# A change to a kernel

A Trainium2 kernel in raw Bass. Each change is traced through the code before it is run; then its result is given, and at the end why.

## The inputs

From the reference program:

~~~python
kernel_name = 'mk_hybrid_d1_jaxref_r8_a5a37f'
~~~

The reference program's inputs, by name, type and shape:

~~~text
L0_attn_a_x: float32 [4, 1024, 128]
L0_attn_a_cos: float32 [256, 128]
L0_attn_a_sin: float32 [256, 128]
L0_attn_a_Wq: float32 [128, 1024]
L0_attn_a_Wk: float32 [128, 3072]
L0_attn_a_Wv: float32 [128, 3072]
L0_attn_a_Wb: float32 [128, 24]
L0_attn_a_Wa: float32 [128, 8]
L0_attn_a_A_log: float32 [8]
L0_attn_a_dt_bias: float32 [8]
L0_attn_a_conv_q: float32 [1024, 4]
L0_attn_a_conv_k: float32 [3072, 4]
L0_attn_a_conv_v: float32 [3072, 4]
L0_attn_a_Wg: float32 [128, 1024]
L0_attn_a_rms_weight: float32 [128]
L0_attn_a_Wo: float32 [1024, 128]
L0_attn_b_ln_g: float32 [128]
L0_attn_b_ln_b: float32 [128]
L0_attn_b_Wx: float32 [128, 128]
L0_attn_b_Ww: float32 [128, 128]
L0_attn_b_bw: float32 [128]
L0_attn_b_Wk: float32 [128, 128]
L0_attn_b_Wv: float32 [128, 128]
L0_attn_b_Wr: float32 [128, 128]
L0_attn_b_Wo: float32 [128, 128]
L0_ffn_router_W: float32 [128, 15]
L0_ffn_router_b: float32 [15]
L0_ffn_sW1: float32 [128, 128]
L0_ffn_sb1: float32 [128]
L0_ffn_sW2: float32 [128, 128]
L0_ffn_sb2: float32 [128]
L0_ffn_eW1: float32 [15, 128, 128]
L0_ffn_eb1: float32 [15, 128]
L0_ffn_eW2: float32 [15, 128, 128]
L0_ffn_eb2: float32 [15, 128]
~~~

## The kernel

This version passes the check below. Parts that the changes do not touch are left out, as marked.

~~~python
import math
from contextlib import ExitStack
import numpy as np
import concourse.bass as bass
from concourse import mybir
F32 = mybir.dt.float32
BF16 = mybir.dt.bfloat16
ALU = mybir.AluOpType
ACT = mybir.ActivationFunctionType
AX = mybir.AxisListType
B, T, D = 4, 1024, 128
NTOK = B * T
NH, NHH, TAPS = 8, 3, 4
# ... lines 14 to 21 left out
TILE = 512
NT = NTOK // TILE
E_N, TOPK = 15, 3
# ... lines 25 to 58 left out
def need(eng, sem, n):
    if n >= 0:
        eng.wait_ge(sem, n + 1)
def prologue(nc, g, fetch):
    NC = T // TC
    QB = NTOK // 128 // B
    with ExitStack() as ctx:
        new_sem = semaphores(nc, ctx)
        sb = lambda n, s: ctx.enter_context(nc.sbuf_tensor("p_" + n, s, F32))
# ... lines 68 to 77 left out
        DEEP = 4
        gm = sb("gm", [128, DEEP, NC, TC])
        ex = g.ex
        pair = [ctx.enter_context(nc.psum_tensor(f"p_pair{i}", [128, 2, TILE], F32)) for i in range(2)]
# ... lines 82 to 89 left out
        raw_mm, x_ev, hat_mm, xn_ev, ga_mm = (sem(n) for n in ("raw_mm", "x_ready", "hat_mm", "xn_ready", "ga_mm"))
# ... lines 91 to 100 left out
        def _(sp):
            src = d["x"].rearrange("b t d -> (b t) d").rearrange("(j p) d -> p j d", p=128)
            sp.dma_start(g.ident[:, :], d["c_ident"]).then_inc(ld_id, 16)
# ... lines 104 to 134 left out
        def _(pe):
            def turn(dst, src, q, sem):
                for a in range(2):
                    for k in range(4):
                        last = nc.tensor.transpose(dst[:, a, 128 * k:128 * k + 128], src[:, QB * q + 4 * a + k, :], g.ident[:, :])
# ... lines 140 to 144 left out
            def hat(q):
                pe.wait_ge(hat_ev, q + 1)
                need(pe, xn_ev, 2 * q - 1)
                turn(HAT, xh, q, hat_mm)
            def gates(q):
                pe.wait_ge(xn_ev, 2 * q + 2)
# ... lines 151 to 161 left out
            gates(0)
            hat(2)
            gates(1)
            gates(2)
            hat(3)
            gates(3)
# ... lines 168 to 172 left out
            for h in range(NH):
                pe.wait_ge(gm_ev, h + 1)
                need(pe, ex_ev, h - 2)
                for a in range(2):
                    last = nc.tensor.matmul(GE[h % 2][:, a, :], after_bd[:, :], gm[:, h % DEEP, 16 * a:16 * (a + 1), :], start=True, stop=True)
                last.then_inc(ge_mm, 1)
        @block.scalar
        def _(act):
            def keep_x(q):
                for a in range(2):
                    act.wait_ge(raw_mm, 2 * q + a + 1)
                    nc.scalar.activation(g.xT[:, q, TILE * a:TILE * (a + 1)], RAW[:, a, :], ACT.Copy).then_inc(x_ev, 1)
            def square(q):
                act.wait_ge(cent_ev, q + 1)
                for j in range(QB * q, QB * (q + 1)):
                    last = nc.scalar.activation(sq[:, j, :], xh[:, j, :], ACT.Square, accum_out=var[:, j:j + 1])
                last.then_inc(sq_ev, 1)
            def keep_xn(q):
                for a in range(2):
                    act.wait_ge(hat_mm, 2 * q + a + 1)
                    nc.scalar.activation(g.xn[:, q, PAD + TILE * a:PAD + TILE * (a + 1)], HAT[:, a, :], ACT.Copy).then_inc(xn_ev, 1)
            for q in range(B):
                square(q)
                keep_x(q)
                if q >= 2:
                    keep_xn(q - 2)
            keep_xn(B - 2)
            keep_xn(B - 1)
            act.wait_ge(min_ev, 1)
            nc.scalar.activation(e[:, :, :], e[:, :, :], ACT.Exp).then_inc(e_ev, 1)
            act.wait_ge(w_in, 16 * 7)
            nc.scalar.activation(small[:, 2, :], small[:, 1, :], ACT.Exp).then_inc(al_ev, 1)
# ... lines 205 to 211 left out
            nc.scalar.activation(gx[:, :, :], GD[:, :, :], ACT.Exp).then_inc(gx_ev, 1)
            for h in range(NH):
                act.wait_ge(ge_mm, h + 1)
                nc.scalar.activation(ex[:, h, :], GE[h % 2][:, :, :].rearrange("p a x -> p (a x)"), ACT.Exp).then_inc(ex_ev, 1)
# ... lines 216 to 232 left out
        def _(dve):
# ... lines 234 to 265 left out
            bias = small[:, 0, :].unsqueeze(2).broadcast_to([128, NH, NC])
            nc.vector.tensor_tensor(z[:, :, :], GA[:, :, NHH * NH:32].rearrange("p c h -> p h c"), bias, ALU.add).then_inc(z_ev, 1)
# ... lines 268 to 291 left out
            def sums(h):
                if h == NH:
                    return
                need(dve, ge_mm, h - DEEP)
                nc.vector.tensor_tensor(gm[:, h % DEEP, :, :], gt[:, h, :].unsqueeze(2).broadcast_to([128, NC, TC]), upto, ALU.mult).then_inc(gm_ev, 1)
            dve.wait_ge(gt_ev, 1)
            for h in range(DEEP - 1):
                sums(h)
            for h in range(NH):
# ... lines 301 to 303 left out
                if h + DEEP - 1 < NH:
                    sums(h + DEEP - 1)
def delta_attention(nc, g):
# ... lines 307 to 313 left out
    with ExitStack() as ctx:
        new_sem = semaphores(nc, ctx)
        sb = lambda n, s, dt=F32: ctx.enter_context(nc.sbuf_tensor(n, s, dt))
# ... lines 317 to 354 left out
        S, Sg = two("S", [128, B, 128]), sb("Sg", [128, B, 128])
# ... lines 356 to 361 left out
        PP, TG = [pb(f"PP{i}", [128, TILE]) for i in range(2)], pb("TG", [128, U, 128])
        ZW, RA, RB, SD = pb("ZW", [128, U, 64]), pb("RA", [128, B, 128]), pb("RB", [128, B, 128]), pb("SD", [128, TILE])
# ... lines 364 to 901 left out
        def _(pe):
# ... lines 903 to 994 left out
            def ktr(N, hf):
# ... lines 996 to 1004 left out
                for u in units_of(hf):
                    last = nc.tensor.transpose(TG[:, u, :], kq[N % 2][:, u, :], g.ident[:, :])
# ... lines 1007 to 1011 left out
                    need(pe, ap_ev[hf], N - 1)
                else:
                    need(pe, kr_ev[hf], N)
                    need(pe, ksum_ev[hf], N)
                for u in units_of(hf):
                    last = mm(gram_bank(N, hf)[0:R, u % HU, :], kq[N % 2][:, u, 0:R], kq[N % 2][:, u, :], start=True, stop=True)
                last.then_inc(gram_mm[hf], 1)
            def vtr(N, hf):
                if not live(N):
                    return
                need(pe, vsilu_ev, N)
                need(pe, ap_ev[hf], last_of(N + BACK - 1))
                need(pe, vr_ev[hf], N - 1)
                for u in units_of(hf):
                    last = nc.tensor.transpose(TG[0:R, u, :], vt[:, u, :], g.ident[:, :])
                last.then_inc(vtr_mm[hf], 1)
            def zm(N):
                if not live(N):
                    return
                pe.wait_ge(ld_da[N % 2], 3 * uses(N))
                need(pe, yev_ev, N - 1)
                for u in range(U):
                    last = mm(ZW[0:64, u, :], apkB[N % 2][:, u, :], Dd[N % 2][:, u, :], start=True, stop=True)
                last.then_inc(zm_mm, 1)
            def wm(N):
                if not live(N):
                    return
                need(pe, zev_ev, N)
                pe.wait_ge(ld_y[N % 2], 3 * uses(N))
                for u in range(U):
                    last = mm(ZW[0:64, u, :], Zt[:, u, :], Yf[N % 2][:, u, BLK:R], start=True, stop=True)
                last.then_inc(wm_mm, 1)
            def m3(N):
                if not live(N):
                    return
                need(pe, w12_ev, N)
                for u in range(U):
                    last = mm(ZW[0:32, u, 32:64], Zt[:, u, 0:32], Yf[N % 2][:, u, 64:96], start=True, stop=True)
                last.then_inc(m3_mm, 1)
            def ot(N):
                if not live(N):
                    return
                need(pe, osb_ev, N)
                for cc in range(NCC):
                    last = nc.tensor.transpose(ot_ps[:, cc * 128:(cc + 1) * 128], osb[:, cc, :], g.ident[:, :])
                last.then_inc(ot_mm, 1)
            def out(N):
                if not live(N):
                    return
                need(pe, og_ev, N)
                mm(SD[:, 0:256], wo[N // KSTEPS % 2][:, :], og[:, :], start=True, stop=True).then_inc(out_mm, 1)
            for f in range(NF):
                r, c = f - BACK - 1, f - BACK
                v_tile(c, 0)
                v_tile(c, 1)
                ktr(f - 1, 1)
                ks(r, 0)
                ktr(f - 1, 0)
                zm(c)
                ot(r - 1)
                w_(r, 0)
                v_tile(c, 2)
                out(r - 1)
                gate_tile(c)
                sr(r, 0)
                k_tile(f, 1)
                o_(r, 0)
                k_tile(f, 0)
                wm(c)
                ks(r, 1)
                gram(f - 1, 0)
                k_tile(f, 2)
                w_(r, 1)
                gram(f - 1, 1)
                k_tile(f, 3)
                o_(r, 1)
                m3(c)
                vtr(c, 1)
                vtr(c, 0)
                sr(r, 1)
# ... lines 1092 to 1097 stand in the diff
        sb = lambda n, s: ctx.enter_context(nc.sbuf_tensor(tag + n, s, F32))
        pb = lambda n: ctx.enter_context(nc.psum_tensor(tag + n, [128, TILE], F32))
        sem = lambda n: new_sem(tag + n)
        per_e = lambda n: [sem(f"{n}{e}") for e in range(NE)]
        w1, w2 = sb("w1", [128, NE, 128]), sb("w2", [128, NE, 128])
        b1, b2 = sb("b1", [128, NE]), sb("b2", [NE, 128])
        rw, rb = sb("rw", [128, E_N]), sb("rb", [128, E_N])
        rows = sb("rows", [128, 2, 4, 128])
        sq = sb("sq", [128, 4, 128])
        nm, var, rs = (sb(n, [128, 2, 4]) for n in ("nm", "var", "rs"))
        mhalf = sb("mhalf", [128, 4])
        xo = sb("xo", [128, 2, 4, 128])
        lg = sb("lg", [128, 4, NE])
        mx, den = sb("mx", [128, 4]), sb("den", [128, 4])
        p20, m20 = sb("p20", [128, 4, 20]), sb("m20", [128, 4, 20])
        top = sb("top", [128, 4, 8])
        held = sb("held", [128, 2])
# ... lines 1115 to 1121 stand in the diff
        py = [pb(f"py{i}") for i in range(2)]
        pl, pt, pr = pb("pl"), pb("pt"), pb("pr")
        turn_bank = lambda n: (py[1] if n == 1 else pr)[:, :].rearrange("p (a d) -> p a d", a=4)
        rows_mm, sum_ev, mean_ev, cent_ev, sq_ev, ve_ev, rs_ev, hat_ev, hat_mm, xn_ev, mhalf_ev = (
            sem(n) for n in ("rows_mm", "row_sum", "row_mean", "centred", "squared", "var_eps", "root", "normed", "hat_mm", "xn_ready", "mhalf"))
        st_mm, st_ev, stored = sem("store_mm"), sem("store_rows"), [sem(f"stored{i}") for i in range(2)]
        h_mm, relu, hs_ev, y_mm = (per_e(n) for n in ("h_mm", "relu", "scaled_h", "y_mm"))
        lg_mm, bias_ev, mx_ev, sub_ev, exp_ev, den_ev, rden_ev, p_ev, top_ev, topf_ev, m_ev, cw_ev, ct_mm, ct_ev, acc_ev = (
            sem(n) for n in ("logit_mm", "biased", "max_ready", "sub_ready", "exp_ready", "den_ready", "rden_ready", "p_ready",
                             "top_ready", "top3_ready", "match_ready", "cw_ready", "ct_mm", "cwt_ready", "acc_ready"))
        zeroed, router_in, w1_in, w2_in, gates_out = (sem(n) for n in ("zeroed", "router_in", "w1_in", "w2_in", "gates_out"))
        gates_in = [[sem(f"gates_in{p}_{k}") for k in range(len(GROUPS))] for p in range(2)]
        block = ctx.enter_context(nc.Block())
        d = g.dram
        x_of = lambda i: g.xT[:, i // 2, TILE * (i % 2):TILE * (i % 2 + 1)]
        xn_of = lambda i: g.xn[:, i // 2, PAD + TILE * (i % 2):PAD + TILE * (i % 2 + 1)]
        @block.sync
        def _(sp):
            sp.dma_start(rw[:, :], d["router_W"], allow_slow_non_contiguous=True).then_inc(router_in, 16)
            sp.dma_start(rb[:, :], d["router_b"].partition_broadcast(128)).then_inc(router_in, 16)
            sp.dma_start(w1[:, 0:E_N, :], d["eW1"].rearrange("e d h -> d e h")).then_inc(w1_in, 16)
            sp.dma_start(w1[:, E_N, :], d["sW1"]).then_inc(w1_in, 16)
            sp.dma_start(b1[:, 0:E_N], d["eb1"].rearrange("e h -> h e"), allow_slow_non_contiguous=True).then_inc(w1_in, 16)
            sp.dma_start(b1[:, E_N:NE], d["sb1"].unsqueeze(1), allow_slow_non_contiguous=True).then_inc(w1_in, 16)
            sp.dma_start(w2[:, 0:E_N, :], d["eW2"].rearrange("e d h -> d e h")).then_inc(w2_in, 16)
            sp.dma_start(w2[:, E_N, :], d["sW2"]).then_inc(w2_in, 16)
            sp.dma_start(b2[0:E_N, :], d["eb2"]).then_inc(w2_in, 16)
            sp.dma_start(b2[E_N:NE, :], d["sb2"].unsqueeze(0)).then_inc(w2_in, 16)
            for n in range(NT):
                sp.wait_ge(ct_ev, n + 1)
                sp.dma_start(gates_d[n % 2], cwt[n % 2][0:E_N, :]).then_inc(gates_out, 16)
                sp.wait_ge(gates_out, 16 * (n + 1))
                need(sp, hs_ev[E_N - 1], n - 2)
                for k, (a, b) in enumerate(GROUPS):
                    sp.dma_start(gates[n % 2][:, a:b, :], gates_d[n % 2, a:b].partition_broadcast(128)).then_inc(gates_in[n % 2][k], 16)
        @block.tensor
        def _(pe):
            mm = nc.tensor.matmul
            def rows_of(n):
                if n >= NT:
                    return
                if n > 1:
                    pe.wait_ge(xn_ev, n)
                for a in range(4):
                    end = nc.tensor.transpose(turn_bank(n)[:, a, :], x_of(n)[:, a * 128:(a + 1) * 128], g.ident[:, :])
                end.then_inc(rows_mm, 1)
            def hat(n):
                if n >= NT:
                    return
                pe.wait_ge(hat_ev, n + 1)
                for a in range(4):
                    end = nc.tensor.transpose(turn_bank(n)[:, a, :], rows[:, n % 2, a, :], g.ident[:, :])
                end.then_inc(hat_mm, 1)
            def r_lg(n):
                if n == 0:
                    pe.wait_ge(router_in, 32)
                pe.wait_ge(xn_ev, n + 1)
                need(pe, bias_ev, n - 1)
                for a in range(4):
                    end = mm(pt[:, a * NE:a * NE + E_N], xn_of(n)[:, a * 128:(a + 1) * 128], rw[:, :], start=True, stop=True)
                end.then_inc(lg_mm, 1)
            def store_turn(n):
                pe.wait_ge(acc_ev, n + 1)
                pe.wait_ge(xn_ev, min(n + 3, NT))
                need(pe, st_ev, n - 1)
                for a in range(4):
                    end = nc.tensor.transpose(turn_bank(0)[:, a, :], x_of(n)[:, a * 128:(a + 1) * 128], g.ident[:, :])
                end.then_inc(st_mm, 1)
            def r_ct(n):
                pe.wait_ge(cw_ev, n + 1)
                need(pe, ct_ev, n - 1)
                for a in range(4):
                    end = nc.tensor.transpose(pl[0:NE, a * 128:(a + 1) * 128], cw[:, a, :], g.ident[:, :])
# ... lines 1195 to 1201 stand in the diff
                if e >= WIDE:
                    pe.wait_ge(relu[e - WIDE], n + 1)
                else:
                    need(pe, relu[NE + e - WIDE], n - 1)
                mm(ph[(n * NE + e) % WIDE][:, :], w1[:, e, :], xn_of(n), start=True, stop=True).then_inc(h_mm[e], 1)
            rows_of(0)
            rows_of(1)
            hat(0)
# ... lines 1210 to 1225 stand in the diff
                        rows_of(n + 2)
                    if e == 11:
                        hat(n + 2)
                    if n + 1 < NT:
                        if e == 0:
                            r_lg(n + 1)
                        if e == 7:
                            r_ct(n + 1)
                    if last and n and e == 14:
                        store_turn(n - 1)
            if last:
                store_turn(NT - 1)
        @block.scalar
        def _(act):
            def square(n):
                if n >= NT:
                    return
                act.wait_ge(cent_ev, n + 1)
                need(act, sq_ev, n - 1)
                for a in range(4):
                    end = nc.scalar.activation(sq[:, a, :], rows[:, n % 2, a, :], ACT.Square, accum_out=var[:, n % 2, a:a + 1])
                end.then_inc(sq_ev, 1)
            def keep_xn(n):
                if n >= NT:
                    return
                act.wait_ge(hat_mm, n + 1)
                nc.scalar.activation(xn_of(n).rearrange("p (a d) -> p a d", a=4), turn_bank(n), ACT.Copy).then_inc(xn_ev, 1)
            def keep_out(n):
                act.wait_ge(st_mm, n + 1)
                if n >= 2:
                    act.wait_ge(stored[n % 2], 16 * (n // 2))
                nc.scalar.activation(xo[:, n % 2, :, :], turn_bank(0), ACT.Copy).then_inc(st_ev, 1)
                act.wait_ge(st_ev, n + 1)
                dst = d["out"].rearrange("b t d -> (b t) d")[TILE * n:TILE * (n + 1), :].rearrange("(a p) d -> p a d", p=128)
                nc.scalar.dma_start(dst, xo[:, n % 2, :, :]).then_inc(stored[n % 2], 16)
# ... lines 1261 to 1266 stand in the diff
            keep_xn(1)
            r_exp(0)
            act.wait_ge(w1_in, 64)
# ... lines 1270 to 1290 stand in the diff
        @block.gpsimd
        def _(pool):
            nc.gpsimd.memset(mhalf[:, :], -0.5).then_inc(mhalf_ev, 1)
            pool.wait_ge(mhalf_ev, 1)
            for n in range(NT):
                pool.wait_ge(ve_ev, n + 1)
                need(pool, hat_ev, n - 2)
                nc.gpsimd.tensor_tensor(rs[:, n % 2, :], var[:, n % 2, :], mhalf[:, :], ALU.pow).then_inc(rs_ev, 1)
        @block.vector
        def _(dve):
            spread = lambda t, n: t[:, n % 2, :].unsqueeze(2).broadcast_to([128, 4, 128])
            def centre(n):
                if n >= NT:
                    return
                dve.wait_ge(rows_mm, n + 1)
                need(dve, mean_ev, n - 2)
                nc.vector.tensor_reduce(nm[:, n % 2, :], turn_bank(n), AX.X, ALU.add).then_inc(sum_ev, 1)
                dve.wait_ge(sum_ev, n + 1)
                nc.vector.tensor_scalar(nm[:, n % 2, :], nm[:, n % 2, :], -1.0 / D, None, ALU.mult).then_inc(mean_ev, 1)
                dve.wait_ge(mean_ev, n + 1)
                need(dve, hat_mm, n - 2)
                nc.vector.tensor_tensor(rows[:, n % 2, :, :], turn_bank(n), spread(nm, n), ALU.add).then_inc(cent_ev, 1)
            def var_eps(n):
                if n >= NT:
                    return
                dve.wait_ge(sq_ev, n + 1)
                nc.vector.tensor_scalar(var[:, n % 2, :], var[:, n % 2, :], 1.0 / D, 1e-5, ALU.mult, ALU.add).then_inc(ve_ev, 1)
            def norm(n):
                if n >= NT:
                    return
                dve.wait_ge(rs_ev, n + 1)
                nc.vector.tensor_tensor(rows[:, n % 2, :, :], rows[:, n % 2, :, :], spread(rs, n), ALU.mult).then_inc(hat_ev, 1)
            def r_sub(n):
                dve.wait_ge(lg_mm, n + 1)
                if n == 0:
                    dve.wait_ge(router_in, 32)
                need(dve, p_ev, n - 1)
                v = lg[:, :, 0:E_N]
                nc.vector.tensor_tensor(v, pt[:, 0:4 * NE].rearrange("p (a e) -> p a e", e=NE)[:, :, 0:E_N], rb[:, :].unsqueeze(1).broadcast_to([128, 4, E_N]), ALU.add).then_inc(bias_ev, 1)
                dve.wait_ge(bias_ev, n + 1)
                nc.vector.tensor_reduce(mx[:, :], v, AX.X, ALU.max).then_inc(mx_ev, 1)
                dve.wait_ge(mx_ev, n + 1)
                nc.vector.tensor_tensor(v, v, mx[:, :].unsqueeze(2).broadcast_to([128, 4, E_N]), ALU.subtract).then_inc(sub_ev, 1)
            def r_top(n):
                dve.wait_ge(exp_ev, n + 1)
                nc.vector.tensor_reduce(den[:, :], lg[:, :, 0:E_N], AX.X, ALU.add).then_inc(den_ev, 1)
                dve.wait_ge(den_ev, n + 1)
                nc.vector.reciprocal(den[:, :], den[:, :]).then_inc(rden_ev, 1)
                dve.wait_ge(rden_ev, n + 1)
                nc.vector.tensor_tensor(p20[:, :, 0:E_N], lg[:, :, 0:E_N], den[:, :].unsqueeze(2).broadcast_to([128, 4, E_N]), ALU.mult).then_inc(p_ev, 1)
                dve.wait_ge(p_ev, n + 1)
                nc.vector.memset(held[:, 0:1], 0.0)
                for a in range(4):
                    end = nc.vector.max(top[:, a, :], p20[:, a, :])
                end.then_inc(top_ev, 1)
                dve.wait_ge(top_ev, n + 1)
                nc.vector.memset(top[:, :, TOPK:8], -1.0).then_inc(topf_ev, 1)
                dve.wait_ge(topf_ev, n + 1)
                nc.vector.memset(held[:, 1:2], 0.0)
                for a in range(4):
                    end = nc.vector.match_replace(m20[:, a, :], top[:, a, :], p20[:, a, :], -2.0)
                end.then_inc(m_ev, 1)
                dve.wait_ge(m_ev, n + 1)
                need(dve, ct_mm, n - 1)
                nc.vector.scalar_tensor_tensor(cw[:, :, 0:E_N], m20[:, :, 0:E_N], -1.5, p20[:, :, 0:E_N], ALU.is_lt, ALU.mult).then_inc(cw_ev, 1)
            def r_cwt(n):
                dve.wait_ge(ct_mm, n + 1)
                need(dve, y_mm[0], n - 2)
                if n >= 2:
                    dve.wait_ge(gates_out, 16 * (n - 1))
                nc.vector.tensor_copy(cwt[n % 2][:, :], pl[0:NE, :]).then_inc(ct_ev, 1)
            nc.vector.memset(p20[:, :, :], -1.0)
            nc.vector.memset(cw[:, :, :], 1.0).then_inc(zeroed, 1)
            dve.wait_ge(zeroed, 1)
            centre(0)
            centre(1)
            var_eps(0)
            norm(0)
            var_eps(1)
            norm(1)
            r_sub(0)
            r_top(0)
            def add(n):
                dve.wait_ge(y_mm[NE - 1], n + 1)
                nc.vector.tensor_tensor(x_of(n), py[n % 2][:, :], x_of(n), ALU.add).then_inc(acc_ev, 1)
            r_cwt(0)
            for n in range(NT):
                for e in range(NE):
                    if n and e == 2:
                        add(n - 1)
                    dve.wait_ge(relu[e], n + 1)
                    if e >= DEEP:
                        dve.wait_ge(y_mm[e - DEEP], n + 1)
                    else:
                        need(dve, y_mm[NE + e - DEEP], n - 1)
# ... lines 1386 to 1394 stand in the diff
                        var_eps(n + 2)
                    if e == 10:
                        norm(n + 2)
                    if n + 1 < NT:
                        if e == 2:
                            r_sub(n + 1)
                        if e == 5:
                            r_top(n + 1)
                        if e == 8:
                            r_cwt(n + 1)
            add(NT - 1)
def decay_attention(nc, g):
    NG = NTOK // 128
    NGB = NG // B
    LV = 7
    MASKED, W = 7, 64
    with ExitStack() as ctx:
        new_sem = semaphores(nc, ctx)
        sb = lambda n, s: ctx.enter_context(nc.sbuf_tensor("b_" + n, s, F32))
        sem = lambda n: new_sem("b_" + n)
        w = sb("w", [128, 6, 128])
        bw, neg_bw = sb("bw", [128, 1]), sb("neg_bw", [128, 1])
        gain = sb("gain", [128, 2])
        masks = sb("masks", [128, MASKED, W])
        bmask = sb("bmask", [128, 128])
        F, rF, kB = (sb(n, [128, NTOK]) for n in ("F", "rF", "kB"))
        V = sb("V", [128, NG, 128])
        Pc = sb("Pc", [128, NG, 2, W])
        loaded, gain_in = sem("loaded"), sem("gain_in")
        d = g.dram
        loads = [(w[:, i, :], d["b_" + n]) for i, n in enumerate(("Wx", "Ww", "Wk", "Wv", "Wr", "Wo"))] + [
            (bw[:, :], d["b_bw"].unsqueeze(1)), (masks[:, :, :].rearrange("p a b -> p (a b)"), d["c_bmasks"]), (bmask[:, :], d["c_bdiag"])]
        def fetch(sp):
            sp.dma_start(gain[:, 0:1], d["b_ln_g"].unsqueeze(1)).then_inc(gain_in, 16)
            sp.dma_start(gain[:, 1:2], d["b_ln_b"].unsqueeze(1)).then_inc(gain_in, 16)
            for dst, src in loads:
                sp.dma_start(dst, src).then_inc(loaded, 16)
        rows, sq = sb("rows", [128, 2, 4, 128]), sb("sq", [128, 4, 128])
        nm, var, rs = (sb(n, [128, 2, 4]) for n in ("nm", "var", "rs"))
        mhalf = sb("mhalf", [128, 4])
        P = sb("P", [128, NG, 2, 128])
        kBr = sb("kBr", [128, NG, 128])
        z1 = sb("z1", [128, 2, TILE])
        S = sb("S", [128, 2, B, 128])
        uS = sb("uS", [128, 2, B, 128])
        oT = sb("oT", [128, 2, B, 128])
        pair = [ctx.enter_context(nc.psum_tensor(f"b_pair{i}", [128, 2, TILE], F32)) for i in range(4)]
        bank = [pair[i // 2][:, i % 2, :] for i in range(8)]
        mm = nc.tensor.matmul
        zx, zx_ev, z_mm, f_ev, k_mm, k_ev, r_mm, r_ev, v_mm, v_ev, nb_ev = (
            sem(n) for n in ("zx", "zx_ready", "z_mm", "f_ready", "k_mm", "k_ready", "r_mm", "r_ready", "v_mm", "v_ready", "neg_bias"))
        p_mm, p_ev, far_ev, up_ev, t_ev, cleared, spread_ev = (
            sem(n) for n in ("p_mm", "p_ready", "far_ready", "up_ready", "rk_updated", "p_cleared", "p_spread"))
        kt_mm, kt_ev, u_mm, u_ev, s_ev, a_mm, o_ev, y_mm, y_ev, z_ev = (
            sem(n) for n in ("kt_mm", "kt_ready", "u_mm", "u_ready", "s_ready", "a_mm", "o_ready", "y_mm", "y_ready", "s_zero"))
        NEAR = MASKED * B
        FAR = [(l, b) for l in range(MASKED, LV + 1) for b in range(B)]
        NP = NEAR + len(FAR)
        pair_of = lambda n: 3 if n < 2 * B else n % 4
        before = {n: max((m for m in range(n) if pair_of(m) == pair_of(n)), default=None) for n in range(NP)}
        far_no = {key: NEAR + i for i, key in enumerate(FAR)}
        rows_mm, sum_ev, mean_ev, cent_ev, sq_ev, ve_ev, rs_ev, hat_ev, hat_mm, xn_ev, mhalf_ev = (
            sem(n) for n in ("rows_mm", "row_sum", "row_mean", "centred", "squared", "var_eps", "root", "normed", "hat_mm", "xn_ready", "mhalf"))
        turned, hatted = (bank[i].rearrange("p (a d) -> p a d", a=4) for i in (4, 5))
        x_of = lambda i: g.xT[:, i // 2, TILE * (i % 2):TILE * (i % 2 + 1)]
        xn_of = lambda i: g.xn[:, i // 2, PAD + TILE * (i % 2):PAD + TILE * (i % 2 + 1)]
        block = ctx.enter_context(nc.Block())
        @block.sync
        def _(sp):
            fetch(sp)
        def steps():
            for i in range(NT):
                yield "tile", i
                for l in range(2):
                    b, odd = divmod(i - 2 - l, 2)
                    if not odd and 0 <= b < B - 1:
                        yield "near", (l, b)
            yield "near", (0, B - 1)
            yield "near", (1, B - 1)
            for l in range(2, LV + 1):
# ... lines 1475 to 1483 left out
        def _(pe):
            def rows_of(i):
                if i >= NT:
                    return
                need(pe, cent_ev, i - 1)
                for a in range(4):
                    last = nc.tensor.transpose(turned[:, a, :], x_of(i)[:, a * 128:(a + 1) * 128], g.ident[:, :])
                last.then_inc(rows_mm, 1)
            def hat(i):
                if i >= NT:
                    return
                pe.wait_ge(hat_ev, i + 1)
                need(pe, xn_ev, i - 1)
                for a in range(4):
                    last = nc.tensor.transpose(hatted[:, a, :], rows[:, i % 2, a, :], g.ident[:, :])
                last.then_inc(hat_mm, 1)
            def tile(i):
                x = xn_of(i)
                rows_of(i + 2)
                pe.wait_ge(xn_ev, i + 1)
# ... lines 1504 to 1516 left out
            def pair_free(n):
                m = before[n]
                if m is None:
                    if pair_of(n) < 3:
                        for ev in (k_ev, r_ev, f_ev, v_ev, xn_ev, cent_ev):
                            pe.wait_ge(ev, NT)
# ... lines 1523 to 1569 left out
            for q in range(NG // 4):
                need(pe, kt_ev, q - 2)
                for a in range(4):
                    i = 4 * q + a
                    last = nc.tensor.transpose(bank[q % 2][:, a * 128:(a + 1) * 128], kB[:, i * 128:(i + 1) * 128], g.ident[:, :])
# ... lines 1575 to 1606 left out
        def _(act):
            def square(i):
                if i >= NT:
                    return
                act.wait_ge(cent_ev, i + 1)
                need(act, sq_ev, i - 1)
                for a in range(4):
                    last = nc.scalar.activation(sq[:, a, :], rows[:, i % 2, a, :], ACT.Square, accum_out=var[:, i % 2, a:a + 1])
                last.then_inc(sq_ev, 1)
            def keep_xn(i):
                if i >= NT:
                    return
                act.wait_ge(hat_mm, i + 1)
                nc.scalar.activation(xn_of(i), bank[5], ACT.Identity, scale=gain[:, 0:1], bias=gain[:, 1:2]).then_inc(xn_ev, 1)
            def tile(i):
# ... lines 1622 to 1625 left out
                nc.scalar.activation(rF[:, TILE * i:TILE * (i + 1)], bank[2], ACT.Sigmoid).then_inc(r_ev, 1)
                keep_xn(i + 1)
                act.wait_ge(z_mm, i + 1)
                nc.scalar.activation(F[:, TILE * i:TILE * (i + 1)], bank[0], ACT.Sigmoid, scale=-1.0, bias=neg_bw[:, :]).then_inc(f_ev, 1)
                square(i + 2)
# ... lines 1631 to 1645 left out
            square(0)
            square(1)
            act.wait_ge(gain_in, 32)
            keep_xn(0)
            act.wait_ge(nb_ev, 1)
            for i in range(NT):
                tile(i)
            act.wait_ge(cleared, NT)
# ... lines 1654 to 1665 left out
        def _(pool):
            nc.gpsimd.memset(mhalf[:, :], -0.5).then_inc(mhalf_ev, 1)
            pool.wait_ge(mhalf_ev, 1)
            for i in range(NT):
# ... lines 1670 to 1674 left out
        def _(dve):
            EPS = 1e-5
            spread = lambda t, i: t[:, i % 2, :].unsqueeze(2).broadcast_to([128, 4, 128])
            def centre(i):
                if i >= NT:
# ... lines 1680 to 1687 left out
            def var_eps(i):
                if i >= NT:
# ... lines 1690 to 1692 left out
            def norm(i):
                if i >= NT:
# ... lines 1695 to 1697 left out
            def tile(i):
# ... lines 1699 to 1702 left out
                nc.vector.tensor_copy(kB[:, TILE * i:TILE * (i + 1)], bank[1]).then_inc(k_ev, 1)
# ... lines 1704 to 1716 left out
            def merge(l, b):
# ... lines 1718 to 1723 left out
                hs = 1 << (l - 1)
                v = lambda t: t[:, s0:s1].rearrange("p (n two h) -> p n two h", two=2, h=hs)
                fv, rv, kv = v(F), v(rF), v(kB)
                sh = [128, T // (2 * hs), hs]
                mid, end = fv[:, :, 0, hs - 1:hs].broadcast_to(sh), fv[:, :, 1, hs - 1:hs].broadcast_to(sh)
# ... lines 1729 to 1773 left out
def build(nc, dram, phases="abcd"):
    with ExitStack() as ctx:
        sb = lambda n, s, dt=F32: ctx.enter_context(nc.sbuf_tensor(n, s, dt))
# ... lines 1777 to 1780 left out
        g.ident = sb("ident", [128, 128])
# ... lines 1782 to 1810 left out
~~~

## The check

Each version is built for the chip and then run in the instruction-level simulator with its race detector on. The run must end, and the outputs must be finite and agree with the reference within bounds. A version can fail by a data race, a semaphore race, a deadlock, NaN or inf, wrong values, a read of memory that it has not written, or a refusal by the build. The simulator fills memory that was never written with NaN and refuses most reads of bytes that still belong to an earlier tile. The race detector takes semaphore waits and drains, with what follows from them, as order. Queue order serves between TensorE's matmuls and transposes, except in the row-tile case below; on another engine it does not order a compute instruction's write after an earlier compute instruction's read, whatever the distance. It also counts as data races, when nothing orders them, two engines on one PSUM bank and 32-partition quadrant, reads included; two matmuls from different row tiles of one tiling mode into one bank and quadrant; and two Pool instructions in which different Q7 cores both read or both write the same 16 partitions, the cores being counted from each operand's start partition. A wait on an engine's compute instruction covers its earlier compute instructions. Most reads of SBUF or PSUM bytes last written under another tensor's name are refused, padding included.

## Change 1, to the kernel above

~~~diff
--- before.py
+++ after.py
@@ -1092,6 +1092,7 @@
 def normed_mixture(nc, g, tag, last=False):
     NE = E_N + 1
     DEEP = 4
+    LEAD = E_N + 1
     GROUPS = [(0, 4), (4, 8), (8, 12), (12, E_N)]
     with ExitStack() as ctx:
         new_sem = semaphores(nc, ctx)
@@ -1115,7 +1116,8 @@
         cw = sb("cw", [128, 4, NE])
         cwt = [sb(f"cwt{i}", [NE, TILE]) for i in range(2)]
         gates = [sb(f"gates{i}", [128, E_N, TILE]) for i in range(2)]
-        hr, hs = sb("hr", [128, DEEP, TILE]), sb("hs", [128, DEEP, TILE])
+        hr, hs = sb("hr", [128, NE, TILE]), sb("hs", [128, DEEP, TILE])
+        warm = sb("warm", [128, 1])
         gates_d = nc.dram_tensor(tag + "gates_d", (2, E_N, TILE), F32, kind="Internal").ap()
         WIDE = 3
         ph = [pb(f"ph{i}") for i in range(WIDE)]
@@ -1195,7 +1197,7 @@
                 end.then_inc(ct_mm, 1)
             def hidden(n, e):
                 n, e = n + e // NE, e % NE
-                if n == NT:
+                if n >= NT:
                     return
                 if e == 0:
                     pe.wait_ge(xn_ev, n + 1)
@@ -1210,16 +1212,18 @@
             r_lg(0)
             hat(1)
             pe.wait_ge(w1_in, 64)
-            hidden(0, 0)
-            hidden(0, 1)
+            for e in range(WIDE):
+                hidden(0, e)
             r_ct(0)
+            for e in range(WIDE, LEAD):
+                hidden(0, e)
             pe.wait_ge(w2_in, 64)
             for n in range(NT):
                 pe.wait_ge(ct_ev, n + 1)
                 need(pe, acc_ev, n - 2)
                 mm(py[n % 2][:, :], b2[:, :], cwt[n % 2][:, :], start=True, stop=False)
                 for e in range(NE):
-                    hidden(n, e + 2)
+                    hidden(n, e + LEAD)
                     pe.wait_ge(hs_ev[e], n + 1)
                     mm(py[n % 2][:, :], w2[:, e, :], hs[:, e % DEEP, :], start=False, stop=e == NE - 1).then_inc(y_mm[e], 1)
                     if e == 1:
@@ -1261,6 +1265,7 @@
             def r_exp(n):
                 act.wait_ge(sub_ev, n + 1)
                 nc.scalar.activation(lg[:, :, 0:E_N], lg[:, :, 0:E_N], ACT.Exp).then_inc(exp_ev, 1)
+            nc.scalar.activation(warm[:, :], g.ident[:, 0:1], ACT.Exp)
             square(0)
             square(1)
             keep_xn(0)
@@ -1270,21 +1275,19 @@
             for n in range(NT):
                 for e in range(NE):
                     act.wait_ge(h_mm[e], n + 1)
-                    if e >= DEEP:
-                        act.wait_ge(hs_ev[e - DEEP], n + 1)
-                    else:
-                        need(act, hs_ev[NE + e - DEEP], n - 1)
-                    nc.scalar.activation(hr[:, e % DEEP, :], ph[(n * NE + e) % WIDE][:, :], ACT.Relu, bias=b1[:, e:e + 1]).then_inc(relu[e], 1)
-                    if n + 1 < NT:
-                        if e == 3:
-                            r_exp(n + 1)
-                    if e == 6:
-                        square(n + 2)
-                    if e == 13:
-                        keep_xn(n + 2)
-                    if last and n and e == 15:
-                        keep_out(n - 1)
+                    need(act, hs_ev[e], n - 1)
+                    nc.scalar.activation(hr[:, e, :], ph[(n * NE + e) % WIDE][:, :], ACT.Relu, bias=b1[:, e:e + 1]).then_inc(relu[e], 1)
+                    if n:
+                        if e == 2:
+                            r_exp(n)
+                        if e == 5:
+                            square(n + 1)
+                        if e == 13:
+                            keep_xn(n + 1)
+                    if last and n > 1 and e == 15:
+                        keep_out(n - 2)
             if last:
+                keep_out(NT - 2)
                 keep_out(NT - 1)
                 for i in range(2):
                     act.wait_ge(stored[i], 16 * (NT // 2))
@@ -1386,9 +1389,9 @@
                     if e < E_N:
                         if e % 4 == 0:
                             dve.wait_ge(gates_in[n % 2][e // 4], 16 * (n // 2 + 1))
-                        nc.vector.tensor_tensor(hs[:, e % DEEP, :], gates[n % 2][:, e, :], hr[:, e % DEEP, :], ALU.mult).then_inc(hs_ev[e], 1)
+                        nc.vector.tensor_tensor(hs[:, e % DEEP, :], gates[n % 2][:, e, :], hr[:, e, :], ALU.mult).then_inc(hs_ev[e], 1)
                     else:
-                        nc.vector.tensor_copy(hs[:, e % DEEP, :], hr[:, e % DEEP, :]).then_inc(hs_ev[e], 1)
+                        nc.vector.tensor_copy(hs[:, e % DEEP, :], hr[:, e, :]).then_inc(hs_ev[e], 1)
                     if e == 4:
                         centre(n + 2)
                     if e == 7:
~~~

### Trace

1. The hunks, in order.
   - `LEAD = E_N + 1`, i.e. 16.
   - `hr` grows from 4 to 16 slots of 512 fp32; new `warm` is [128, 1].
   - `hidden` returns on `n >= NT`.
   - The PE preamble runs `hidden(0, 0..15)` around `r_ct(0)`. In the loop `hidden(n, e + 2)` becomes `hidden(n, e + LEAD)`, touching `ph`, `h_mm` and `relu`.
   - ACT gains a warm `Exp` on `g.ident`.
   - In the ACT loop, the relu waits on `hs_ev[e]` and writes `hr[:, e, :]`. `r_exp(n)` is at e=2, `square(n + 1)` at e=5, `keep_xn(n + 1)` at e=13 and `keep_out(n - 2)` at e=15, with one more `keep_out` at the tail.
   - DVE reads `hr[:, e, :]`.

2. Space. `hr` adds 12 x 2048 = 24576 bytes. The mixture's own printed tensors come to about 135252 bytes per partition: `gates` 61440, `hr` 32768, `hs` 8192, `w1` and `w2` 16384, the rest about 16.5 KB. `g.xT` is 16384, `g.xn` about as much, and `g.ex`, if it lives beside them, 32768. That is about 197 KiB against the roughly 208 KiB usable that the Trainium skill's SBUF page gives. The allocation lines of `g` are left out, so the total cannot be closed exactly; nothing printed exceeds the limit.

3. The warm activation. `g.ident` is loaded in the prologue's block and already serves transposes there. `warm` is written once and read by nobody. Operands are SBUF fp32 on ACT, which is legal. Closed.

4. PE preamble. NT=8, WIDE=3. `hidden(0, 0..2)` calls `need(pe, relu[...], -1)`, no wait, and fills ph[0..2]. `r_ct(0)` waits `cw_ev >= 1`, which needs DVE `r_top(0)`, which needs ACT `r_exp(0)`; that stands before the relu loop. `hidden(0, 3)` waits `relu[0] >= 1`: ACT needs `h_mm[0]` and `w1_in`, both available. For n=0 the relu has no `hs_ev` wait, so all 16 relus can run. No cycle.

5. Does trip 0 of the loop deadlock, with ACT one trip ahead?
   - PE e=0: `hidden(1, 0)` waits `xn_ev >= 2` (preamble) and `relu[13] >= 1` (preamble work). `r_lg(1)` follows.
   - DVE e=2: `r_sub(1)` gives `sub_ev` = 2. ACT trip 1, e=2: `r_exp(1)` waits for it. DVE e=5: `r_top(1)` waits `exp_ev >= 2`; ACT needs only `h_mm[2] >= 2`, from PE e=2.
   - DVE e=4: `centre(2)` after PE `rows_of(2)` at e=1. ACT trip 1, e=5: `square(2)`, needing `h_mm[5] >= 2`; PE reaches e=5 after `relu[2] >= 2`. DVE e=7: `var_eps(2)` gets `sq_ev` = 3.
   - PE e=7: `r_ct(1)`; DVE e=8: `r_cwt(1)`; DVE e=10: `norm(2)`; PE e=11: `hat(2)`; ACT trip 1, e=13: `keep_xn(2)`. PE trip 1, e=0 waits `xn_ev >= 3`, supplied there.
   No cycle. The shape repeats for a middle trip, and at n=7 `hidden(8, e)` returns.

6. `hr` and `ph` reuse. The relu for trip n, slot e waits `hs_ev[e] >= n`, the DVE read of that slot in trip n-1. `ph` slot (16n+e)%3 is rewritten three hidden tiles later, and `hidden` waits the relu three back: `relu[e - WIDE] >= n + 1`, or `relu[13 + e] >= n`. `hs` reuse is still held by `y_mm`. All closed.

7. The bank `pr`, when `last` is False. `rows_of(n + 2)` waits `xn_ev >= n + 2`, so the copy by `keep_xn(n + 1)` has finished before `pr` is overwritten. `hat(n + 2)` waits `hat_ev`, after `centre` read the bank. Closed.

8. The bank `pr` when `last` is True. `store_turn` writes `turn_bank(0)`, which is `pr`, the bank that `hat(n + 2)` uses for every tile but 1. Question: in trip n at e=14, is `keep_xn(n + 2)` done reading? Take n=1.
   - PE e=11: `hat(3)` fills `pr`, `hat_mm` = 4.
   - PE e=14: `store_turn(0)` waits `acc_ev >= 1` and `pe.wait_ge(xn_ev, min(n + 3, NT))` with n=0, i.e. `xn_ev >= 3`. That value comes from `keep_xn(2)`. Reading tile 3 out of `pr` is `keep_xn(3)`, which raises `xn_ev` to 4.
   Before the change the order came indirectly: PE at e=14 had waited `hs_ev[14] >= 2`, DVE had waited `relu[14] >= 2`, and ACT issued that relu after `keep_xn(3)` at e=13 of trip 1.
   Now `keep_xn(3)` sits in ACT trip 2 at e=13. `relu[14] >= 2` belongs to ACT trip 1, long before it. PE's other wait, in `hidden(2, 14)`, is `relu[11] >= 3`, which is ACT trip 2, e=11, still before e=13.

9. Could anything else order the pair? ACT reaches `keep_xn(3)` after `h_mm[13] >= 3` (PE trip 1, e=13) and `hs_ev[13] >= 2`; `hat_mm >= 4` is already met. None waits for `store_turn(0)`. `st_mm` is first waited in `keep_out(0)` at ACT trip 2, e=15, after `keep_xn(3)`. So the PE transposes of the store and the ACT copy share `pr` with no order either way. If PE goes first, `xn` of tile 3 receives unnormalised rows of tile 0; if the two overlap, it is the PSUM collision that the Trainium skill's PSUM page describes for one bank and quadrant.

10. A second place in the same bank. `keep_out(0)` is at ACT trip 2, e=15, after `relu[15]`. PE trip 2, e=1 runs `rows_of(4)` into `pr` after `xn_ev >= 4` (ACT trip 2, e=13) and, through `hidden(3, 1)`, `relu[14] >= 3`. Neither covers `keep_out(0)`, and `rows_of` has no `st_ev` wait. The stored rows of tile 0 can be overwritten before they are copied. Formerly `hidden(n, 3)` waited `relu[0]` of the trip after `keep_out`'s; with `keep_out` moved one ACT trip later that cover is gone.

11. The tail. `keep_out(6)` waits `st_mm >= 7` (PE trip 7, e=14), and `keep_out(7)` waits `st_mm >= 8` (after the loop). `need(pe, st_ev, n - 1)` in `store_turn(7)` is met by `keep_out(6)`. No hang.

12. Weighing. Space, deadlock, `hr` and `ph` close on the printed lines. In the last mixture, `store_turn(0)` writing `pr` against `keep_xn(3)` reading it has no ordering wait on any schedule and comes first; `rows_of(4)` against `keep_out(0)` is next. Wrong values could follow, but the detector should name the unordered accesses first. The forecast is a data race on the PSUM bank `pr`.

Verdict before the run: it fails with a data race (chance of passing: 4 in 100).

### Result

The version failed with a data race.

~~~text
PsumBankConflict: PSUM bank conflict (core 0): Activation READ(f2pr) and the earlier PE WRITE(f2pr) both use PSUM bank 7, partitions 0-31, and nothing orders them: the earlier instruction is PE instruction #14666 and engine Activation is only synchronized with PE instructions through #14659.
Prior Instruction I-62171 :  PE Matmult out=[dt.float32@f2pr_set+384:[[512, 128], [1, 128]]] in=[dt.float32@ident_set:[[128, 128], [1, 128]], dt.float32@xT_set+384:[[4096, 128], [1, 128]]] start_tensor_calc=True stop_tensor_calc=True is_transpose=True tile_size=(128, 128) tile_position=(0, 0)  update:S[f2store_mm]++1
Current Instruction I-62862 : ACT Activation wait:S[f2hat_mm]>=4 out=[dt.float32@xn_set+1542:[[4108, 128], [1, 512]]] in=[dt.float32@f2pr_set:[[512, 128], [1, 512]], 0, 1, 0] func=ActivationFunctionType.Copy  update:S[f2xn_ready]++1
~~~

## Trying a fix

Steps 8 and 9 found this fault. The prior PE instruction, with `f2store_mm`, is the last transpose of `store_turn(0)`; Activation's `f2hat_mm>=4` is `keep_xn(3)`. `xn_ev >= 3` proves only `keep_xn(2)`, so `min(n + 4, NT)` is needed. Step 10's gap needs `st_ev` in `rows_of`, under `last`.

~~~diff
--- before.py
+++ after.py
@@ -1165,4 +1165,6 @@
                 if n > 1:
                     pe.wait_ge(xn_ev, n)
+                if last:
+                    need(pe, st_ev, n - 4)
                 for a in range(4):
                     end = nc.tensor.transpose(turn_bank(n)[:, a, :], x_of(n)[:, a * 128:(a + 1) * 128], g.ident[:, :])
@@ -1185,5 +1187,5 @@
             def store_turn(n):
                 pe.wait_ge(acc_ev, n + 1)
-                pe.wait_ge(xn_ev, min(n + 3, NT))
+                pe.wait_ge(xn_ev, min(n + 4, NT))
                 need(pe, st_ev, n - 1)
                 for a in range(4):
~~~

`store_turn(m)` in PE trip m+1 then follows `keep_xn(m+3)`, whose inputs `h_mm[13]`, `hs_ev[13]` and `hat_mm` are issued earlier in that trip. `rows_of(m+4)` in PE trip m+2 follows `keep_out(m)`, whose relus and store transposes were supplied by trip m+1. Neither wait closes a cycle, and no space is added. The risk is deadlock through a left-out line or another fault hidden behind the first; the printed order makes both unlikely. Chance of passing: 90 in 100.

The patched version passed the check.

The run confirms that the two waits together remove the reported conflict without a deadlock in the simulator; the patched version was not run on a chip. The patch cures the fault and keeps the lead and the 16 `hr` slots. It gives up the freedom of PE to start a store or `rows_of` before ACT has emptied `pr`. No run tested the `st_ev` hunk alone, so its need rests on the code.

## Why change 1 failed

The rule that decides is that two engines on one PSUM bank and quadrant need an order. It comes from the check's race detector, and the Trainium skill's PSUM page says the same.

Before the change a chain of relu and `hs_ev` waits gave that order, as step 8 traces, although the count in `store_turn` was already one tile short.

A chip could be harmed too: overlap raises `PSUM_COLLISION` with wrong reads, and a store that goes first puts raw rows into `xn` (not run).

The trace in hindsight. The forecast before the first run was right. Steps 8 and 9 decided it, and the message names exactly the pair that they found.

Step 2 rested on left-out lines for `g`; the run reached the simulator, so the build did not refuse the kernel for space. The pass of the patched version, with the same buffers and lead, supports the findings of no cycle in steps 4, 5 and 11. Step 5 says that ACT needs only `h_mm[2] >= 2` for `r_exp(1)` once `sub_ev` is there, which leaves out a wait: the relu before it also waits `hs_ev[2] >= 1`. DVE raises that at e=2 of trip 0, before `r_sub(1)`, so the finding of no cycle holds.

Step 10's second fault was not reported. The code supports it, and the patched version closes it with its `st_ev` wait, but no run had that fault alone.

To carry over. When a change lets one engine run further ahead or moves a PSUM evacuation to a later trip, recount for each writer of that bank which semaphore value the last reader raises. An order that came only through a chain of other waits may be gone.
